# A change to a kernel

A Trainium2 kernel in raw Bass. Each change is traced through the code before it is run; then its result is given, and at the end why.

## The inputs

From the reference program:

~~~python
kernel_name = 'mk_adaln_d2_jaxref_r8_c6f0e7'
~~~

The reference program's inputs, by name, type and shape:

~~~text
L0_attn_x: float32 [1, 2048, 128]
L0_attn_delta: float32 [128, 2, 1]
L0_attn_alpha: float32 [128, 2, 1]
L0_attn_beta: float32 [128, 2, 1]
L0_attn_gamma: float32 [128, 2]
L0_attn_omega: float32 [128]
L0_ffn_norm_w: float32 [128]
L0_ffn_wq: float32 [128, 2048]
L0_ffn_keys: float32 [8, 32, 2, 128]
L0_ffn_expert_down: float32 [1024, 128]
L0_ffn_expert_up: float32 [1024, 128]
L0_c: float32 [1, 128]
L0_wmod: float32 [128, 768]
L1_attn_W_qkv: float32 [128, 384]
L1_attn_b_qkv: float32 [384]
L1_attn_ln_w: float32 [128]
L1_attn_ln_b: float32 [128]
L1_ffn_wqkv: float32 [2, 128, 1536]
L1_ffn_q_scale: float32 [2, 64]
L1_ffn_k_scale: float32 [2, 64]
L1_ffn_wo: float32 [2, 512, 128]
L1_ffn_ln_g: float32 [2, 128]
L1_ffn_ln_b: float32 [2, 128]
L1_ffn_w1: float32 [2, 128, 682]
L1_ffn_b1: float32 [2, 682]
L1_ffn_w2: float32 [2, 341, 128]
L1_ffn_b2: float32 [2, 128]
L1_c: float32 [1, 128]
L1_wmod: float32 [128, 768]
~~~

## The kernel

This version passes the check below. Parts that the changes do not touch are left out, as marked.

~~~python
from contextlib import ExitStack
import numpy as np
import concourse.bass as bass
from concourse import mybir
from concourse.alu_op_type import AluOpType as ALU
ACT = mybir.ActivationFunctionType
AX_X = mybir.AxisListType.X
F32 = mybir.dt.float32
BF16 = mybir.dt.bfloat16
P = 128
T = 2048
D = 128
TILE = 128
NT = T // TILE
CH = 512
NC = T // CH
CT = CH // TILE
EPS = 1e-5
EH, NK, TOPK = 8, 32, 16
NE = NK * NK
EB = NE // P
CAND = sum(TOPK // (i + 1) for i in range(TOPK))
SPAN = 32
LAYERS, H, DH, WIN = 2, 8, 64, 64
INNER = H * DH
QK_SCALE = 8.0
KEYS = WIN + TILE
HID = D * 4 * 2 // 3
HB = [(0, P), (P, P), (2 * P, HID - 2 * P)]
MASKED = -1e37
LOWEST = -3.0e38
def build(nc, x, delta, alpha, beta, gamma, omega, norm_w, wq, keys, e_down, e_up, c0, wmod0,
          w_qkv, b_qkv, ln_w, ln_b, wqkv, q_scale, k_scale, wo, ln_g, ln_bb, w1, b1, w2, b2,
          c1, wmod1, rotary, out):
    with ExitStack() as ctx:
        def sb(name, shape, dt=F32):
            return ctx.enter_context(nc.sbuf_tensor(name, shape, dt))
        def sem(name):
            return ctx.enter_context(nc.semaphore(name))
        PS = ctx.enter_context(nc.psum_tensor("PS", [P, 8 * CH], F32))
        def bank(b, n=CH):
            return PS[:, b * CH:b * CH + n]
        arena = sb("arena", [P, 9 * NE])
        def carve(start, *shape):
            n = int(np.prod(shape))
            v = arena[:, start:start + n]
            return v.rearrange("p (a b) -> p a b", a=shape[0]) if len(shape) == 2 else v
        x_tok = sb("x_tok", [P, NT, D])
# ... lines 49 to 51 left out
        ZB = sb("ZB", [P, 1 + T])
        ident = sb("ident", [P, P])
        ident_bf = sb("ident_bf", [P, P], BF16)
# ... lines 55 to 65 left out
        rotL = sb("rotL", [P, NT, 4 * DH])
        flat = rotL[:, :, :].rearrange("p a b -> p (a b)")
# ... lines 68 to 77 left out
        wqkv_s = sb("wqkv_s", [P, LAYERS, 3 * INNER])
        wo_s = sb("wo_s", [P, LAYERS, INNER // P, D])
        w1_s = sb("w1_s", [P, LAYERS, 2 * HID])
        w2_s = sb("w2_s", [P, LAYERS, 3, D])
        b1_s = sb("b1_s", [P, LAYERS, 6])
# ... lines 83 to 95 stand in the diff
            counted.extend(made)
            return made
        ld_x, ld_mod, ld_w0, ld_w1, ld_early, ld_late = (
# ... lines 99 to 101 left out
        pool_step, dve_step = sem("pool_step"), sem("dve_step")
        CD, CA, CB, CG, CO, CN, CBQ, CBK, CLW, CLB, CC = 0, 2, 4, 6, 8, 9, 10, 11, 12, 13, 14
# ... lines 104 to 122 left out
        for l in range(LAYERS):
# ... lines 124 to 128 left out
            for j, s in enumerate((q_scale, k_scale)):
                row = s[l:l + 1, :]
# ... lines 131 to 137 left out
        xT_ps, xT_done, tr_ps, tr_done = count("xT_ps xT_done tr_ps tr_done")
        fold_ps, fold_done, rot_ready = count("fold_ps fold_done rot_ready")
        cen_ready, sq_ready, var_ready, ln_ready = count("cen_ready sq_ready var_ready ln_ready")
        rstd_ready, nrm_ready, aff_ready = count("rstd_ready nrm_ready aff_ready")
        y_ready, silu_ready, x1_done = count("y_ready silu_ready x1_done")
# ... lines 143 to 157 stand in the diff
        ysum, silu_s = carve(2 * CH, 2, CH), carve(4 * CH, 2, CH)
        xn = sb("xn", [P, 2, TILE])
        sims = sb("sims", [P, 2, 2 * EH * NK])
        rest = sb("rest", [P, 2 * EH, NK])
        srt = sb("srt", [P, 2 * EH, TOPK])
        cand = sb("cand", [P, EH, CAND])
        cand2 = sb("cand2", [P, EH, CAND])
# ... lines 165 to 171 stand in the diff
        q1 = sb("q1", [P, 2, TILE])
        k1 = sb("k1", [P, 2, TILE])
        v1 = sb("v1", [P, 2, D])
        sc = sb("sc", [P, 2, TILE + SPAN])
        sq2 = carve(0 * NE, 2 * INNER)
        ss = sb("ss", [P, 2 * H])
        lnss = sb("lnss", [P, 2 * H])
        rr = sb("rr", [P, 2 * H])
# ... lines 180 to 195 stand in the diff
        hh = carve(3 * CH, 3, CH)
        fin = carve(4 * NE, 2, CH)
        def turns(eng, base, ahead, step):
            looped = (NT - ahead) // 2
            with eng.Fori(0, looped) as p:
                for u in range(2):
                    step(2 * p + (base + u), u, (2 * p + u) * TILE, NT)
            for t in range(2 * looped, NT):
                step(base + t, t % 2, t * TILE, NT - 1 - t)
# ... lines 205 to 207 left out
        def plain(eng):
            eng.sem_inc(passed, 1)
        def cols_at(buf, off, n, rows=slice(0, P)):
            return buf[rows, bass.ds(off, n)]
        def place(h):
            return (h % 2) * (H // 2) + h // 2
# ... lines 214 to 219 stand in the diff
            for s in counted:
                sp.sem_inc(s, START)
            sp.dma_start(x_tok[:, :, :], x[0].rearrange("(n p) d -> p n d", p=P)).then_inc(ld_x, 16)
# ... lines 223 to 240 left out
            for c in range(NC):
                sp.wait_ge(fin_out, START + c + 1)
                sp.dma_start(o_v[:, c * CT:(c + 1) * CT, :], x_tok[:, c * CT:(c + 1) * CT, :]).then_inc(stored, 16)
# ... lines 244 to 247 left out
        def _(pool):
            n = [0]
            def step(ins):
                n[0] += 1
                ins.then_inc(pool_step, 1)
                pool.wait_ge(pool_step, n[0])
# ... lines 254 to 257 left out
            step(nc.gpsimd.memset(ema[:, :], 0.0))
            step(nc.gpsimd.affine_select(out=ident[:, :], in_=ident[:, :], compare_op=ALU.not_equal, fill=1.0,
                                         base=0, pattern=[[-1, P]], channel_multiplier=1))
            nc.gpsimd.tensor_tensor(center[:, :], center[:, :], ident[:, :], ALU.add).then_inc(const_ready, 1)
            nc.gpsimd.memset(band[:, :], 1.0)
# ... lines 263 to 273 stand in the diff
            step(nc.gpsimd.affine_select(out=own, in_=own, compare_op=ALU.is_ge, fill=0.0,
                                         base=SPAN - 1, pattern=[[-1, P]], channel_multiplier=1))
# ... lines 276 to 287 stand in the diff
                                              rscale[:, l:l + 1, :].to_broadcast([P, NT, 4 * DH]), ALU.mult)
                ins.then_inc(rot_ready, 1)
            def pair_sums(t, u, off, left):
                pool.wait_ge(sim_ready, t + (START + 1))
                for h in range(EH):
                    pool.wait_ge(kept_ready, t * EH + (START + h - 3))
                    a = sims[:, u, h * NK:(h + 1) * NK].unsqueeze(2).to_broadcast([P, NK, NK])
                    b = sims[:, u, (EH + h) * NK:(EH + h + 1) * NK].unsqueeze(1).to_broadcast([P, NK, NK])
                    nc.gpsimd.tensor_tensor(sums[:, h % 4, :].rearrange("p (a b) -> p a b", a=NK), a, b,
                                            ALU.add).then_inc(sum_ready, 1)
            turns(pool, 0, 0, pair_sums)
            pool.wait_ge(ld_late, N_LATE)
            pool.wait_ge(ld_w1, N_W1)
            pool.wait_ge(fold_ps, START + 1)
            for l in range(LAYERS):
# ... lines 303 to 315 stand in the diff
            for dst, src in small[0:EARLY]:
                act.dma_start(dst, src, allow_slow_non_contiguous=True).then_inc(ld_early, 16)
            for c in range(NC):
                act.wait_ge(xT_ps, START + c + 1)
                A.copy(XT[:, c * CH:(c + 1) * CH], bank(c)).then_inc(xT_done, 1)
# ... lines 321 to 326 left out
            def norm(k, dst, scale, bias, free=None):
# ... lines 328 to 330 left out
                for u in range(2):
                    act.wait_ge(var_ready, k + (START + u + 1))
                    act.wait_ge(nrm_ready, k + (START + u - 1))
                    A.activation(rstd[:, u, :], bank(2 + u), ACT.Ln, bias=eps_c[:, 0:1]).then_inc(ln_ready, 1)
                for u in range(2):
                    act.wait_ge(ln_ready, k + (START + u + 1))
                    A.activation(rstd[:, u, :], rstd[:, u, :], ACT.Exp, scale=-0.5).then_inc(rstd_ready, 1)
                for u in range(2):
# ... lines 339 to 341 left out
                    A.activation(dst(u), nrm[:, u, :], ACT.Identity, scale=scale, bias=bias).then_inc(aff_ready, 1)
# ... lines 343 to 345 left out
            for g in range(7):
# ... lines 347 to 349 left out
                A.copy(dst, bank(4 + g % 2).rearrange("p (a b) -> p a b", a=4)).then_inc(tr_done, 1)
            act.wait_ge(fold_ps, START + 1)
            A.copy(fold[:, :], bank(6)).then_inc(fold_done, 1)
# ... lines 353 to 385 left out
            A.copy(xn[:, 1, :], HT[:, TILE:2 * TILE]).then_inc(xn_ready, 1)
# ... lines 387 to 397 left out
            def copy_hc(t, u, off):
                act.wait_ge(qkv_ps, t + (START - 1))
                plain(act)
                A.copy(hc[:, u, :], cols_at(HT, off, TILE)).then_inc(hc_ready, 1)
            def bias_qk(t, u):
# ... lines 403 to 405 left out
                A.activation(k1[:, u, :], bank(u)[:, TILE:2 * TILE], ACT.Identity,
                             bias=cols[:, CBK:CBK + 1]).then_inc(qk_ready, 1)
            act.wait_ge(aff_ready, START + 3 * NC)
            A.copy(hc[:, 0, :], HT[:, 0:TILE]).then_inc(hc_ready, 1)
            A.copy(hc[:, 1, :], HT[:, TILE:2 * TILE]).then_inc(hc_ready, 1)
            bias_qk(0, 0)
            def band_attend(t, u, off, left):
# ... lines 413 to 418 left out
                A.copy(cols_at(HT, off, TILE), bank(4 + u, TILE)).then_inc(ctx_done, 1)
# ... lines 420 to 423 left out
            for l in range(LAYERS):
                base = NT * l
                act.wait_ge(*((za_done, START + NC * l) if l else (aff_ready, START + 5 * NC)))
                def shifted(t, u, off):
                    act.wait_ge(v2_ps, t + (START - 1))
                    plain(act)
                    A.copy(hc[0:DH, u, :], cols_at(ZA, off + 1, TILE, slice(0, DH)))
                    A.copy(hc[DH:P, u, :], cols_at(ZA, off, TILE, slice(DH, P))).then_inc(hs_ready, 1)
# ... lines 432 to 440 stand in the diff
                    act.wait_ge(lnss_ready, t + (START + 1))
                    act.wait_ge(rotq_ready, t + START)
                    act.wait_ge(rotk_ready, t + START)
# ... lines 444 to 464 stand in the diff
                inv_norms(base)
# ... lines 466 to 472 stand in the diff
                    copy_pT(t)
                    if left >= 1:
                        copy_kT(t + 1, 1 - u)
# ... lines 476 to 485 stand in the diff
                        shifted(t + 3, 1 - u, off + 3 * TILE)
                turns(act, base, 3, attend)
                chunk_pairs(act, 5 + l, lambda k, c: norm(k, lambda u: cols_at(HT, (c + u) * CH, CH),
                                                          cols[:, CLG + l:CLG + l + 1], cols[:, CLBB + l:CLBB + l + 1]))
                with act.Fori(NC * l, NC * (l + 1)) as c:
                    for b, (o, m) in enumerate(HB):
                        act.wait_ge(up_ps, c * 3 + (START + b + 1))
                        act.wait_ge(hh_ready, c * 3 + (START + b - 2))
                        A.activation(gate[0:m, b, :], PS[0:m, (5 + b % 2) * CH:(6 + b % 2) * CH], ACT.Gelu,
                                     bias=b1_s[0:m, l, 3 + b:4 + b]).then_inc(gate_ready, 1)
                if l < LAYERS - 1:
                    exp_and_ln()
            for c in range(NC):
                act.wait_ge(finT_ps, START + c + 1)
                A.copy(x_tok[:, c * CT:(c + 1) * CT, :], bank(c % 2).rearrange("p (a b) -> p a b", a=CT)).then_inc(fin_out, 1)
        @block.tensor
        def _(pe):
            def mm(o, w, m, start=True, stop=True):
                return nc.tensor.matmul(o, w, m, start=start, stop=stop)
            def add(o, w, m, start=False):
                return nc.tensor.matmul(o, w, m, start=start, stop=True, skip_group_check=True)
# ... lines 507 to 544 left out
            ins.then_inc(fold_ps, 1)
# ... lines 546 to 558 left out
            def hidden(t, u):
                pe.wait_ge(gelu_ready, t + START)
                for e in range(EB):
                    ins = mm(PS[:, 2 * CH + e * P:2 * CH + (e + 1) * P], downT[:, e * P:(e + 1) * P], xn[:, u, :])
                ins.then_inc(hid_ps, 1)
            def weights(t):
# ... lines 565 to 571 stand in the diff
                        pe.wait_ge(kept_used, t * EH + (START + EH))
                        pe.sem_inc(weightT_ps, 1)
            def experts_out(t, u):
# ... lines 575 to 593 left out
            pe.wait_ge(x2_done, START + NT)
# ... lines 595 to 609 left out
            def context(t, u):
# ... lines 611 to 615 left out
                add(o[:, 0:SPAN], v1[:, 1 - u, :], sc[:, u, TILE:TILE + SPAN]).then_inc(ctx_ps, 1)
# ... lines 617 to 625 left out
            pe.wait_ge(ctx_done, START + NT)
# ... lines 627 to 630 left out
            for l in range(LAYERS):
                base = NT * l
                def project_qk(t, u):
                    pe.wait_ge(hs_ready, t + (START + 1))
                    pe.wait_ge(qT_ready, t + START)
                    pe.wait_ge(kT_ready, t + START)
# ... lines 637 to 643 stand in the diff
                    pe.wait_ge(rotk_ready, t + (START + 1))
                    pe.wait_ge(sq2_ready, t + (START + 1))
                    for g in range(H):
                        ins = nc.tensor.transpose(PS[:, 4 * CH + g * P:4 * CH + (g + 1) * P], ra[:, g * P:(g + 1) * P], ident[:, :])
# ... lines 648 to 692 stand in the diff
                project_qk(base, 0)
                turn_qk(base)
                masked_scores(base, 0, mask0_bf)
                project_qk(base + 1, 1)
# ... lines 697 to 713 stand in the diff
                    pe.wait_ge(aff_ready, START + (6 + l) * NC)
                    hn = cols_at(HT, (c - NC * l) * CH, CH)
                    for b, (o, m) in enumerate(HB):
# ... lines 717 to 721 left out
                        mm(PS[0:m, (5 + b % 2) * CH:(6 + b % 2) * CH], w1_s[:, l, HID + o:HID + o + m], hn).then_inc(up_ps, 1)
# ... lines 723 to 735 left out
        def _(dve):
            V = nc.vector
            n = [0]
            def step(ins):
                n[0] += 1
                ins.then_inc(dve_step, 1)
                dve.wait_ge(dve_step, n[0])
# ... lines 743 to 750 left out
            for op, s, b in ((ALU.mult, 1, ALU.max), (ALU.mult, 0, None)):
                for l in range(2):
                    for j in (2, 5):
# ... lines 754 to 756 left out
                        else:
                            ins = V.tensor_tensor(mod[:, o:o + 1], mod[:, o:o + 1], sgn[:, o:o + 1], op)
# ... lines 759 to 767 left out
            def norm(k):
                for u in range(2):
                    dve.wait_ge(rstd_ready, k + (START + u + 1))
                    dve.wait_ge(aff_ready, k + (START + u - 1))
                    V.tensor_tensor(nrm[:, u, :], bank(u), rstd[:, u, :], ALU.mult).then_inc(nrm_ready, 1)
            chunk_pairs(dve, 0, lambda k, c: norm(k))
            def ema_scan(c):
# ... lines 775 to 786 left out
                V.scalar_tensor_tensor(out=ysum[:, u, :], in0=scan2[:, :], scalar=ema[:, 3:4], in1=ysum[:, u, :],
                                       op0=ALU.mult, op1=ALU.add).then_inc(y_ready, 1)
            def ema_out(c):
                dve.wait_ge(silu_ready, START + c + 1)
                xt = XT[:, c * CH:(c + 1) * CH]
                V.scalar_tensor_tensor(out=xt, in0=silu_s[:, c % 2, :], scalar=mod[:, 2:3], in1=xt,
                                       op0=ALU.mult, op1=ALU.add).then_inc(x1_done, 1)
# ... lines 794 to 798 left out
            def rms(k, c):
                norm(k)
                for u in range(2):
                    dve.wait_ge(rms_ready, c + (START + u + 1))
                    V.scalar_tensor_tensor(out=cols_at(HT, (c + u) * CH, CH), in0=h2[:, u, :], scalar=cols[:, CN:CN + 1],
# ... lines 804 to 810 stand in the diff
                dve.wait_ge(eout_ps, t + START)
                V.tensor_tensor(hidw[:, :], PS[:, 4 * CH:6 * CH], gelu_s[:, u, :], ALU.mult).then_inc(hidw_ready, 1)
            def residual(t, u, off):
                dve.wait_ge(eout_ps, t + (START + 1))
                xt = cols_at(XT, off, TILE)
                V.scalar_tensor_tensor(out=xt, in0=bank(6 + u, TILE), scalar=mod[:, 5:6], in1=xt,
                                       op0=ALU.mult, op1=ALU.add).then_inc(x2_done, 1)
            def peer(t, u, off, left, first=False):
                done = [0]
                def link(ins):
                    done[0] += 1
                    ins.then_inc(dve_step, 1)
                    dve.wait_ge(dve_step, t * PER + (before + done[0]))
                    if not first:
                        plain(dve)
                dve.wait_ge(sim_ready, t + (START + 1))
# ... lines 827 to 871 stand in the diff
            peer(0, 0, 0, NT, first=True)
            peer(1, 1, TILE, NT)
            with dve.Fori(1, NT // 2) as p:
# ... lines 875 to 882 left out
            def bias_v(t, u):
                dve.wait_ge(qkv_ps, t + (START + 1))
                dve.wait_ge(ctx_ps, t + START)
                V.tensor_tensor(v1[:, u, :], bank(6 + u, TILE), bv_b[:, :], ALU.add).then_inc(v_ready, 1)
            bias_v(0, 0)
            def band_attend(t, u, off, left):
                dve.wait_ge(score_ps, t + (START + 1))
                V.scalar_tensor_tensor(out=sc[:, u, :], in0=bank(2 + u, TILE + SPAN), scalar=1.0 / float(np.sqrt(D * SPAN)),
                                       in1=band[:, :], op0=ALU.mult, op1=ALU.mult).then_inc(score_ready, 1)
# ... lines 892 to 894 left out
            def norm_out(k, c):
                norm(k)
                for u in range(2):
                    dve.wait_ge(aff_ready, k + (START + u + 1))
                    xt = cols_at(XT, (c + u) * CH, CH)
                    V.scalar_tensor_tensor(out=xt, in0=h2[:, u, :], scalar=mod[:, 8:9], in1=xt,
                                           op0=ALU.mult, op1=ALU.add).then_inc(x3_done, 1)
            chunk_pairs(dve, 3, norm_out)
            chunk_pairs(dve, 4, lambda k, c: norm(k))
            for l in range(LAYERS):
                base = NT * l
                dve.wait_ge(rot_ready, START + l + 1)
                q4 = PS[:, 4 * CH:6 * CH].rearrange("p (j h d) -> p j h d", j=2, h=H)
# ... lines 908 to 924 stand in the diff
                    dve.wait_ge(sq2_ready, t + (START + 1))
                    V.tensor_reduce(ss[:, :], sq2[:, :].rearrange("p (g d) -> p g d", d=DH), AX_X, ALU.add).then_inc(sssum_ready, 1)
# ... lines 927 to 929 left out
                    v = ra[:, 0:INNER].rearrange("p (g d) -> p g d", d=DH)
                    V.tensor_tensor(v, v, rr[:, 0:H].unsqueeze(2).to_broadcast([P, H, DH]), ALU.mult).then_inc(rotq_ready, 1)
                def copy_qT(t):
# ... lines 933 to 971 stand in the diff
                turns(dve, base, 2, attend)
                def shift(k, c):
                    for u in range(2):
                        off = (c + u) * CH
                        dve.wait_ge(cen_ready, k + (START + u - 1))
                        V.tensor_copy(zs[0:DH, u, :], cols_at(ZB, off + 1, CH, slice(0, DH)))
                        V.tensor_copy(zs[DH:P, u, :], cols_at(ZB, off, CH, slice(DH, P))).then_inc(zs_ready, 1)
                    norm(k)
                chunk_pairs(dve, 5 + l, shift)
                with dve.Fori(NC * l, NC * (l + 1)) as c:
                    off = (c - NC * l) * CH
                    dve.wait_ge(down_ps, c + START)
                    for b, (o, m) in enumerate(HB):
                        dve.wait_ge(gate_ready, c * 3 + (START + b + 1))
                        V.scalar_tensor_tensor(out=hh[0:m, b, :], in0=PS[0:m, (3 + b % 2) * CH:(4 + b % 2) * CH],
                                               scalar=b1_s[0:m, l, b:b + 1], in1=gate[0:m, b, :],
                                               op0=ALU.add, op1=ALU.mult).then_inc(hh_ready, 1)
                    dve.wait_ge(down_ps, c + (START + 1))
                    V.scalar_tensor_tensor(out=cols_at(ZA, off + 1, CH), in0=bank(7), scalar=cols[:, CB2 + l:CB2 + l + 1],
                                           in1=cols_at(ZB, off + 1, CH), op0=ALU.add, op1=ALU.add).then_inc(za_done, 1)
            for c in range(NC):
                dve.wait_ge(finT_ps, START + c - 1)
                V.scalar_tensor_tensor(out=fin[:, c % 2, :], in0=ZA[:, c * CH + 1:(c + 1) * CH + 1], scalar=mod[:, 11:12],
                                       in1=XT[:, c * CH:(c + 1) * CH], op0=ALU.mult, op1=ALU.add).then_inc(fin_ready, 1)
def rotary_tables():
# ... lines 997 to 1002 left out
    base = (half + f(0.4 * DH)) / f(1.4 * DH)
    power = (t - f(T // 2)) / f(WIN // 2)
    scale = np.power(base[None, :], power[:, None]).astype(f)
    scale = np.concatenate([scale, scale], -1)
# ... lines 1007 to 1027 left out
~~~

## The check

Each version is built for the chip and then run in the instruction-level simulator with its race detector on. The run must end, and the outputs must be finite and agree with the reference within bounds. A version can fail by a data race, a semaphore race, a deadlock, NaN or inf, wrong values, a read of memory that it has not written, or a refusal by the build. The simulator fills memory that was never written with NaN and refuses most reads of bytes that still belong to an earlier tile.

## Change 1, to the kernel above

~~~diff
--- before.py
+++ after.py
@@ -83,13 +83,13 @@
         rot_s = sb("rot_s", [P, NT, 4 * DH])
         rscale = sb("rscale", [P, LAYERS, 4 * DH])
         band = sb("band", [P, P + SPAN])
-        mask_bf = sb("mask_bf", [P, KEYS], BF16)
-        mask0_bf = sb("mask0_bf", [P, KEYS], BF16)
+        mask_bf = sb("mask_bf", [P, KEYS + WIN], BF16)
+        mask0_bf = sb("mask0_bf", [P, KEYS + WIN], BF16)
         sq_s = sb("sq_s", [P, 2, CH])
         rstd = sb("rstd", [P, 2, CH])
         nrm = sb("nrm", [P, 2, CH])
         h2 = sb("h2", [P, 2, CH])
-        START = 4
+        START = 8
         counted = []
         def count(names):
             made = [sem(n) for n in names.split()]
@@ -143,15 +143,15 @@
         h2sq_ready, ms_ready, rmsln_ready, rms_ready, xn_done = count("h2sq_ready ms_ready rmsln_ready rms_ready xn_done")
         xn_ready, sim_ps, sim_ready, hid_ps, gelu_ready = count("xn_ready sim_ps sim_ready hid_ps gelu_ready")
         weightT_ps, hidw_ready, eout_ps, x2_done = count("weightT_ps hidw_ready eout_ps x2_done")
-        sum_ready, kept_ready, kept_used = count("sum_ready kept_ready kept_used")
+        sum_ready, kept_ready, kept_used, thr_ready = count("sum_ready kept_ready kept_used thr_ready")
         hc_ready, qkv_ps, qk_ready, v_ready = count("hc_ready qkv_ps qk_ready v_ready")
         score_ps, score_ready, ctx_ps, ctx_done, x3_done = count("score_ps score_ready ctx_ps ctx_done x3_done")
         hs_ready, qk2_ps, v2_ps, v2_ready, sq2_ready, ss_ready = count("hs_ready qk2_ps v2_ps v2_ready sq2_ready ss_ready")
         lnss_ready, r_ready, rot1_ready, rotq_ready, rotk_ready = count("lnss_ready r_ready rot1_ready rotq_ready rotk_ready")
         ra_ready, sssum_ready, mx_ready, rinv_ready = count("ra_ready sssum_ready mx_ready rinv_ready")
         qkT_ps, qT_ready, kT_ready, sim2_ps, max_ready, p_ready = count("qkT_ps qT_ready kT_ready sim2_ps max_ready p_ready")
-        pT_ps, pT_ready, pTw_ready, pv_ps, o_ready = count("pT_ps pT_ready pTw_ready pv_ps o_ready")
-        oT_ps, oT_ready, wo_ps, zb_done = count("oT_ps oT_ready wo_ps zb_done")
+        pT_ps, pT_ready, pTo_ready, pTw_ready, pv_ps, pn_ready = count("pT_ps pT_ready pTo_ready pTw_ready pv_ps pn_ready")
+        kw_ready, vw_ready, oT_ready, wo_ps, zb_done = count("kw_ready vw_ready oT_ready wo_ps zb_done")
         zs_ready, up_ps, gate_ready, hh_ready, down_ps, za_done = count("zs_ready up_ps gate_ready hh_ready down_ps za_done")
         fin_ready, finT_ps, fin_out = count("fin_ready finT_ps fin_out")
         scan1, scan2 = carve(0, CH), carve(CH, CH)
@@ -165,7 +165,8 @@
         top = sb("top", [P, EH, TOPK])
         thr = sb("thr", [P, EH])
         sums = carve(0, 4, NE)
-        kept = carve(4 * NE, 2, NE)
+        tok = x_tok[:, :, :].rearrange("p a b -> p (a b)")
+        kept = [v[:, i * NE:(i + 1) * NE] for v, m in ((arena[:, 4 * NE:6 * NE], 2), (flat, 4), (tok, 2)) for i in range(m)]
         gelu_s = carve(6 * NE, 2, NE)
         hidw = carve(8 * NE, NE)
         hc = sb("hc", [P, 2, TILE])
@@ -180,16 +181,16 @@
         ra = carve(1 * NE, 2 * INNER)
         rb = carve(2 * NE, 2 * INNER)
         qT = sb("qT", [P, H // 2, TILE])
-        kT = sb("kT", [P, 2, H // 2, TILE])
-        v2 = sb("v2", [P, 2, INNER])
+        kT = sb("kT", [P, 2, H // 2, WIN + KEYS])
+        v2 = carve(6 * NE + 3 * H * WIN, INNER)
+        vw = sb("vw", [P, 2, INNER])
         mx = sb("mx", [P, H])
         nmx = sb("nmx", [P, H])
-        pr = sb("pr", [P, WIN + H * KEYS])
+        pr = carve(6 * NE, H // 2, 2 * KEYS)
         rsum = sb("rsum", [P, H])
         rinv = sb("rinv", [P, H])
         pT = carve(3 * NE, H, TILE)
-        pTw = carve(4 * NE, H, TILE)
-        o_s = carve(5 * NE, INNER)
+        pTw = carve(4 * NE, H // 2, TILE)
         oT = carve(5 * NE + INNER, INNER // P, TILE)
         zs = carve(3 * NE, 2, CH)
         gate = carve(0, 3, CH)
@@ -214,6 +215,8 @@
         def scores_of(h):
             o = (place(h) // 2) * CH + (place(h) % 2) * KEYS
             return PS[:, o:o + KEYS]
+        def keys_of(row, odd):
+            return row[:, 0:KEYS] if odd else row[:, WIN:WIN + KEYS]
         block = ctx.enter_context(nc.Block())
         @block.sync
         def _(sp):
@@ -263,11 +266,11 @@
             nc.gpsimd.memset(mask_bf[:, :], 0.0)
             nc.gpsimd.memset(k1[:, :, :], 0.0)
             nc.gpsimd.memset(v1[:, :, :], 0.0)
-            nc.gpsimd.memset(kT[:, 1, :, :], 0.0)
-            nc.gpsimd.memset(v2[:, 1, :], 0.0)
+            nc.gpsimd.memset(kT[:, 0, :, 0:WIN], 0.0)
+            nc.gpsimd.memset(kT[:, 0, :, KEYS:KEYS + WIN], 0.0)
+            nc.gpsimd.memset(vw[:, 0, :], 0.0)
             nc.gpsimd.memset(ZA[:, 0:1], 0.0)
-            nc.gpsimd.memset(ZB[:, 0:1], 0.0)
-            step(nc.gpsimd.memset(pr[:, 0:WIN], 0.0))
+            step(nc.gpsimd.memset(ZB[:, 0:1], 0.0))
             own = band[:, 0:P]
             step(nc.gpsimd.affine_select(out=own, in_=own, compare_op=ALU.is_ge, fill=0.0,
                                          base=0, pattern=[[1, P]], channel_multiplier=-1))
@@ -276,12 +279,15 @@
             prev = band[:, P:P + SPAN]
             step(nc.gpsimd.affine_select(out=prev, in_=prev, compare_op=ALU.is_ge, fill=0.0,
                                          base=SPAN - 1 - P, pattern=[[-1, SPAN]], channel_multiplier=1))
-            step(nc.gpsimd.affine_select(out=mask_bf[:, :], in_=mask_bf[:, :], compare_op=ALU.is_ge, fill=MASKED,
+            m, m0 = mask_bf[:, 0:KEYS], mask0_bf[:, 0:KEYS]
+            step(nc.gpsimd.affine_select(out=m, in_=m, compare_op=ALU.is_ge, fill=MASKED,
                                          base=WIN, pattern=[[-1, KEYS]], channel_multiplier=1))
-            step(nc.gpsimd.affine_select(out=mask_bf[:, :], in_=mask_bf[:, :], compare_op=ALU.is_ge, fill=MASKED,
+            step(nc.gpsimd.affine_select(out=m, in_=m, compare_op=ALU.is_ge, fill=MASKED,
                                          base=0, pattern=[[1, KEYS]], channel_multiplier=-1))
-            step(nc.gpsimd.affine_select(out=mask0_bf[:, :], in_=mask_bf[:, :], compare_op=ALU.is_ge, fill=MASKED,
+            step(nc.gpsimd.affine_select(out=m0, in_=m, compare_op=ALU.is_ge, fill=MASKED,
                                          base=-WIN, pattern=[[1, KEYS]], channel_multiplier=0))
+            nc.gpsimd.tensor_copy(mask_bf[:, KEYS:KEYS + WIN], mask_bf[:, 0:WIN])
+            nc.gpsimd.tensor_copy(mask0_bf[:, KEYS:KEYS + WIN], mask0_bf[:, 0:WIN])
             nc.gpsimd.tensor_copy(ident_bf[:, :], ident[:, :]).then_inc(masks_ready, 1)
             def rotary_table(l):
                 ins = nc.gpsimd.tensor_tensor(rotL[:, :, :], rot_s[:, :, :],
@@ -303,13 +309,32 @@
                 if l:
                     pool.wait_ge(rot1_ready, START + NT * l)
                 rotary_table(l)
-                def scale_k(t, u, off, left):
+                def scale_k(t):
                     pool.wait_ge(ra_ready, t + (START + 1))
                     pool.wait_ge(r_ready, t + (START + 1))
                     v = ra[:, INNER:2 * INNER].rearrange("p (g d) -> p g d", d=DH)
                     nc.gpsimd.tensor_tensor(v, v, rr[:, H:2 * H].unsqueeze(2).to_broadcast([P, H, DH]),
                                             ALU.mult).then_inc(rotk_ready, 1)
-                turns(pool, NT * l, 0, scale_k)
+                def keep_window(t, u):
+                    pool.wait_ge(kT_ready, t + (START + 1))
+                    nc.gpsimd.tensor_copy(kT[0:DH, 1 - u, :, KEYS:KEYS + WIN], kT[0:DH, u, :, TILE:KEYS])
+                    nc.gpsimd.tensor_copy(kT[DH:P, 1 - u, :, 0:WIN], kT[DH:P, u, :, TILE:KEYS]).then_inc(kw_ready, 1)
+                def keep_values(t, u):
+                    pool.wait_ge(v2_ready, t + (START + 1))
+                    nc.gpsimd.tensor_copy(vw[0:WIN, 1 - u, :], v2[WIN:P, :])
+                    nc.gpsimd.tensor_copy(vw[WIN:P, 1 - u, :], v2[WIN:P, :]).then_inc(vw_ready, 1)
+                base = NT * l
+                scale_k(base)
+                keep_window(base, 0)
+                scale_k(base + 1)
+                keep_values(base, 0)
+                def attend(t, u, off, left):
+                    if left >= 1:
+                        keep_window(t + 1, 1 - u)
+                        keep_values(t + 1, 1 - u)
+                    if left >= 2:
+                        scale_k(t + 2)
+                turns(pool, base, 2, attend)
         @block.scalar
         def _(act):
             A = nc.scalar
@@ -432,9 +457,10 @@
                 def squares(t):
                     act.wait_ge(rot1_ready, t + (START + 1))
                     A.activation(sq2[:, :], PS[:, 4 * CH:6 * CH], ACT.Square).then_inc(sq2_ready, 1)
-                def copy_v(t, u):
+                def copy_v(t):
                     act.wait_ge(v2_ps, t + (START + 1))
-                    A.copy(v2[:, u, :], bank(6)).then_inc(v2_ready, 1)
+                    act.wait_ge(vw_ready, t + START)
+                    A.copy(v2[:, :], bank(6)).then_inc(v2_ready, 1)
                 def inv_norms(t):
                     act.wait_ge(ss_ready, t + (START + 1))
                     A.activation(lnss[:, :], ss[:, :], ACT.Ln).then_inc(lnss_ready, 1)
@@ -444,21 +470,20 @@
                     A.activation(rr[:, :], lnss[:, :], ACT.Exp, scale=-0.5).then_inc(r_ready, 1)
                 def copy_kT(t, u):
                     act.wait_ge(qkT_ps, t + (START + 1))
-                    A.copy(kT[:, u, :, :], bank(5).rearrange("p (a b) -> p a b", a=H // 2)).then_inc(kT_ready, 1)
+                    A.copy(kT[:, u, :, WIN:KEYS], bank(5).rearrange("p (a b) -> p a b", a=H // 2)).then_inc(kT_ready, 1)
                 def exps(t):
-                    act.wait_ge(max_ready, t + (START + 1))
-                    for h in range(H):
-                        ins = A.activation(pr[:, WIN + h * KEYS:WIN + (h + 1) * KEYS], scores_of(h), ACT.Exp,
-                                           scale=QK_SCALE, bias=nmx[:, place(h):place(h) + 1],
-                                           accum_out=rsum[:, h:h + 1])
-                        if h % 4 == 3:
-                            ins.then_inc(p_ready, 1)
+                    for j in range(2):
+                        act.wait_ge(max_ready, 2 * t + (START + j + 1))
+                        for h in range(j, H, 2):
+                            ins = A.activation(pr[:, h // 2, j * KEYS:(j + 1) * KEYS], scores_of(h), ACT.Exp, scale=QK_SCALE, bias=nmx[:, place(h):place(h) + 1],
+                                               accum_out=rsum[:, place(h):place(h) + 1])
+                        ins.then_inc(p_ready, 1)
                 def copy_pT(t):
-                    act.wait_ge(pT_ps, t + (START + 1))
-                    A.copy(pT[:, :, :], PS[:, 0:2 * CH].rearrange("p (a b) -> p a b", a=H)).then_inc(pT_ready, 1)
+                    act.wait_ge(pT_ps, 3 * t + (START + 1))
+                    A.copy(pT[:, 0:H // 2, :], bank(0).rearrange("p (a b) -> p a b", b=TILE)).then_inc(pT_ready, 1)
                 def copy_oT(t):
-                    act.wait_ge(oT_ps, t + (START + 1))
-                    A.copy(oT[:, :, :], bank(7).rearrange("p (a b) -> p a b", a=INNER // P)).then_inc(oT_ready, 1)
+                    act.wait_ge(pv_ps, t + (START + 1))
+                    A.copy(oT[:, :, :], bank(6).rearrange("p (a b) -> p a b", a=INNER // P)).then_inc(oT_ready, 1)
                 shifted(base, 0, 0)
                 shifted(base + 1, 1, TILE)
                 squares(base)
@@ -466,7 +491,7 @@
                 copy_kT(base, 0)
                 exps(base)
                 squares(base + 1)
-                copy_v(base, 0)
+                copy_v(base)
                 inv_norms(base + 1)
                 shifted(base + 2, 0, 2 * TILE)
                 def attend(t, u, off, left):
@@ -476,10 +501,10 @@
                     copy_oT(t)
                     if left >= 1:
                         exps(t + 1)
+                    if left >= 1:
+                        copy_v(t + 1)
                     if left >= 2:
                         squares(t + 2)
-                    if left >= 1:
-                        copy_v(t + 1, 1 - u)
                     if left >= 2:
                         inv_norms(t + 2)
                     if left >= 3:
@@ -565,7 +590,7 @@
                 for h in range(EH):
                     pe.wait_ge(kept_ready, t * EH + (START + h + 1))
                     for e in range(EB):
-                        ins = add(PS[:, 4 * CH + e * P:4 * CH + (e + 1) * P], kept[:, h % 2, e * P:(e + 1) * P],
+                        ins = add(PS[:, 4 * CH + e * P:4 * CH + (e + 1) * P], kept[h][:, e * P:(e + 1) * P],
                                   ident[:, :], start=(h == 0 and e % 4 == 0))
                     ins.then_inc(kept_used, 1)
                     if h == EH - 1:
@@ -637,7 +662,7 @@
                     mm(bank(4), hc[:, u, :], wqkv_s[:, l, 0:INNER])
                     mm(bank(5), hc[:, u, :], wqkv_s[:, l, INNER:2 * INNER]).then_inc(qk2_ps, 1)
                 def project_v(t, u):
-                    pe.wait_ge(o_ready, t + START)
+                    pe.wait_ge(oT_ready, t + START)
                     mm(bank(6), hc[:, u, :], wqkv_s[:, l, 2 * INNER:3 * INNER]).then_inc(v2_ps, 1)
                 def turn_qk(t):
                     pe.wait_ge(rotq_ready, t + (START + 1))
@@ -648,45 +673,46 @@
                     ins.then_inc(qkT_ps, 1)
                 def masked_scores(t, u, m):
                     pe.wait_ge(pT_ready, t + START)
+                    pe.wait_ge(pTo_ready, t + START)
                     pe.wait_ge(pTw_ready, t + START)
                     for h in range(H):
-                        add(scores_of(h), ident_bf[:, :], m[:, :], start=(place(h) % 2 == 0))
+                        add(scores_of(h), ident_bf[:, :], keys_of(m, h % 2), start=(place(h) % 2 == 0))
                     pe.wait_ge(qT_ready, t + (START + 1))
                     pe.wait_ge(kT_ready, t + (START + 1))
-                    for h in range(H):
-                        rows = slice(DH * (h % 2), DH * (h % 2) + DH)
-                        add(scores_of(h)[:, 0:WIN], qT[rows, h // 2, :], kT[rows, 1 - u, h // 2, WIN:TILE])
-                        ins = add(scores_of(h)[:, WIN:KEYS], qT[rows, h // 2, :], kT[rows, u, h // 2, :])
-                    ins.then_inc(sim2_ps, 1)
+                    pe.wait_ge(kw_ready, t + START)
+                    for j in range(2):
+                        for h in range(j, H, 2):
+                            rows = slice(DH * j, DH * j + DH)
+                            ins = add(scores_of(h), qT[rows, h // 2, :], keys_of(kT[rows, u, h // 2, :], j))
+                        ins.then_inc(sim2_ps, 1)
                 def turn_p(t):
-                    for h in range(H):
-                        if h % 4 == 0:
-                            pe.wait_ge(p_ready, 2 * t + (START + h // 4 + 1))
-                            if h == 0:
-                                pe.wait_ge(p_ready, 2 * t + (START + 2))
-                        o = WIN + h * KEYS
-                        nc.tensor.transpose(PS[:, h * P:(h + 1) * P], pr[:, o + WIN:o + KEYS], ident[:, :])
-                        ins = nc.tensor.transpose(PS[:, 2 * CH + h * P:2 * CH + (h + 1) * P], pr[:, o - WIN:o + WIN], ident[:, :])
-                    ins.then_inc(pT_ps, 1)
+                    for j in range(3):
+                        if j < 2:
+                            pe.wait_ge(pn_ready, 2 * t + (START + j + 1))
+                        for g in range(H // 2):
+                            o = (0, TILE + 2 * WIN, TILE)[j]
+                            ins = nc.tensor.transpose(bank(j)[:, g * P:(g + 1) * P], pr[:, g, o:o + P], ident[:, :])
+                        ins.then_inc(pT_ps, 1)
                 def weigh_v(t, u):
-                    pe.wait_ge(pT_ready, t + (START + 1))
+                    pe.wait_ge(v2_ready, t + (START + 1))
+                    pe.wait_ge(vw_ready, t + START)
+                    for j in range(2):
+                        pe.wait_ge((pT_ready, pTo_ready)[j], t + (START + 1))
+                        for g in range(H // 2):
+                            h = 2 * g + j
+                            add(bank(6)[DH * j:DH * j + DH, g * P:(g + 1) * P], v2[:, h * DH:(h + 1) * DH],
+                                pT[:, (H // 2) * j + g, :], start=(g == 0))
                     pe.wait_ge(pTw_ready, t + (START + 1))
-                    pe.wait_ge(v2_ready, t + (START + 1))
-                    for h in range(H):
-                        o = bank(6)[:, h * DH:(h + 1) * DH]
-                        add(o, pT[:, h, :], v2[:, u, h * DH:(h + 1) * DH], start=(h == 0))
-                    for h in range(H):
-                        o = bank(6)[:, h * DH:(h + 1) * DH]
-                        ins = add(o, pTw[WIN:P, h, :], v2[WIN:P, 1 - u, h * DH:(h + 1) * DH])
+                    for j in range(2):
+                        rows = slice(WIN * j, WIN * j + WIN)
+                        for g in range(H // 2):
+                            h = 2 * g + j
+                            ins = add(bank(6)[DH * j:DH * j + DH, g * P:(g + 1) * P], vw[rows, u, h * DH:(h + 1) * DH],
+                                      pTw[rows, g, :])
                     ins.then_inc(pv_ps, 1)
-                def turn_o(t):
-                    pe.wait_ge(o_ready, t + (START + 1))
-                    pe.wait_ge(zb_done, t + START)
-                    for g in range(INNER // P):
-                        ins = nc.tensor.transpose(bank(7)[:, g * P:(g + 1) * P], o_s[:, g * P:(g + 1) * P], ident[:, :])
-                    ins.then_inc(oT_ps, 1)
                 def project_o(t):
                     pe.wait_ge(oT_ready, t + (START + 1))
+                    pe.wait_ge(zb_done, t + START)
                     for g in range(INNER // P):
                         ins = mm(bank(7, TILE), wo_s[:, l, g, :], oT[:, g, :], g == 0, g == INNER // P - 1)
                     ins.then_inc(wo_ps, 1)
@@ -697,17 +723,15 @@
                 project_v(base, 0)
                 def attend(t, u, off, left):
                     turn_p(t)
+                    weigh_v(t, u)
                     if left >= 1:
                         turn_qk(t + 1)
-                    weigh_v(t, u)
-                    if left >= 1:
                         masked_scores(t + 1, 1 - u, mask_bf)
-                    turn_o(t)
                     if left >= 2:
                         project_qk(t + 2, u)
+                    project_o(t)
                     if left >= 1:
                         project_v(t + 1, 1 - u)
-                    project_o(t)
                 turns(pe, base, 2, attend)
                 chunk_pairs(pe, 5 + l, lambda k, c: norm(k, lambda u: zs[:, u, :], (zs_ready, c + NC * l)))
                 with pe.Fori(NC * l, NC * (l + 1)) as c:
@@ -804,7 +828,7 @@
                                            in1=rstd[:, u, :], op0=ALU.mult, op1=ALU.mult).then_inc(xn_done, 1)
             chunk_pairs(dve, 1, rms)
             before = n[0]
-            PER = 8
+            PER = 13
             def hidden_weights(t, u):
                 dve.wait_ge(weightT_ps, t + (START + 1))
                 dve.wait_ge(gelu_ready, t + (START + 1))
@@ -827,45 +851,52 @@
                 if not first:
                     plain(dve)
                 s = sims[:, u, :].rearrange("p (g k) -> p g k", k=NK)
-                G = range(2 * EH)
-                for g in G:
-                    ins = V.max(srt[:, g, 0:8], s[:, g, :])
-                link(ins)
-                for g in G:
-                    ins = V.match_replace(out=rest[:, g, :], in_to_replace=srt[:, g, 0:8], in_values=s[:, g, :],
-                                          imm_value=LOWEST)
-                link(ins)
-                for g in G:
-                    ins = V.max(srt[:, g, 8:16], rest[:, g, :])
-                link(ins)
+                def stages(n, *ops):
+                    due = [None, None]
+                    for i, op in enumerate(ops):
+                        for lot in range(2):
+                            if due[lot] is not None:
+                                dve.wait_ge(dve_step, t * PER + (before + due[lot]))
+                                if not first:
+                                    plain(dve)
+                            for g in range(lot * n // 2, (lot + 1) * n // 2):
+                                ins = op(g)
+                            done[0] += 1
+                            ins.then_inc(dve_step, 1)
+                            due[lot] = done[0]
+                    dve.wait_ge(dve_step, t * PER + (before + done[0]))
+                    if not first:
+                        plain(dve)
+                stages(2 * EH,
+                       lambda g: V.max(srt[:, g, 0:8], s[:, g, :]),
+                       lambda g: V.match_replace(out=rest[:, g, :], in_to_replace=srt[:, g, 0:8], in_values=s[:, g, :],
+                                                 imm_value=LOWEST),
+                       lambda g: V.max(srt[:, g, 8:16], rest[:, g, :]))
                 A, B = srt[:, 0:EH, :], srt[:, EH:2 * EH, :]
                 o = 0
                 for i in range(5):
                     m = TOPK // (i + 1)
                     V.tensor_tensor(cand[:, :, o:o + m], A[:, :, i:i + 1].to_broadcast([P, EH, m]), B[:, :, 0:m], ALU.add)
                     o += m
-                for i in range(5, 8):
-                    V.tensor_tensor(cand[:, :, o:o + 2], A[:, :, i:i + 1].to_broadcast([P, EH, 2]), B[:, :, 0:2], ALU.add)
-                    o += 2
+                V.tensor_tensor(cand[:, :, o:o + 6].rearrange("p h (i j) -> p h i j", j=2),
+                                A[:, :, 5:8].unsqueeze(3).to_broadcast([P, EH, 3, 2]),
+                                B[:, :, 0:2].unsqueeze(2).to_broadcast([P, EH, 3, 2]), ALU.add)
+                o += 6
                 link(V.tensor_tensor(cand[:, :, o:CAND], A[:, :, 8:16], B[:, :, 0:1].to_broadcast([P, EH, 8]), ALU.add))
-                for h in range(EH):
-                    ins = V.max(top[:, h, 0:8], cand[:, h, :])
-                link(ins)
-                for h in range(EH):
-                    ins = V.match_replace(out=cand2[:, h, :], in_to_replace=top[:, h, 0:8], in_values=cand[:, h, :],
-                                          imm_value=LOWEST)
-                link(ins)
-                for h in range(EH):
-                    ins = V.max(top[:, h, 8:16], cand2[:, h, :])
-                link(ins)
-                link(V.tensor_scalar(thr[:, :], top[:, :, TOPK - 1], 0.0, None, ALU.max))
+                stages(EH,
+                       lambda h: V.max(top[:, h, 0:8], cand[:, h, :]),
+                       lambda h: V.match_replace(out=cand2[:, h, :], in_to_replace=top[:, h, 0:8], in_values=cand[:, h, :],
+                                                 imm_value=LOWEST),
+                       lambda h: V.max(top[:, h, 8:16], cand2[:, h, :]))
+                V.tensor_scalar(thr[:, :], top[:, :, TOPK - 1], 0.0, None, ALU.max).then_inc(thr_ready, 1)
                 assert done[0] == PER
                 if not first:
                     hidden_weights(t - 1, 1 - u)
+                dve.wait_ge(thr_ready, t + (START + 1))
                 for h in range(EH):
                     dve.wait_ge(sum_ready, t * EH + (START + h + 1))
-                    dve.wait_ge(kept_used, t * EH + (START + h - 1))
-                    V.scalar_tensor_tensor(out=kept[:, h % 2, :], in0=sums[:, h % 4, :], scalar=thr[:, h:h + 1],
+                    dve.wait_ge(kept_used, t * EH + (START + h + 1 - EH))
+                    V.scalar_tensor_tensor(out=kept[h], in0=sums[:, h % 4, :], scalar=thr[:, h:h + 1],
                                            in1=sums[:, h % 4, :], op0=ALU.is_ge, op1=ALU.mult).then_inc(kept_ready, 1)
                 if not first:
                     residual(t - 1, 1 - u, off - TILE)
@@ -908,17 +939,20 @@
                 a4 = ra[:, :].rearrange("p (j h d) -> p j h d", j=2, h=H)
                 b4 = rb[:, :].rearrange("p (j h d) -> p j h d", j=2, h=H)
                 hd = DH // 2
-                def rotate(t, nt):
-                    dve.wait_ge(qk2_ps, t + (START + 1))
-                    dve.wait_ge(qkT_ps, t + START)
+                def rotate(t, nt, halves=(0, 1)):
+                    if 0 in halves:
+                        dve.wait_ge(qk2_ps, t + (START + 1))
+                        dve.wait_ge(qkT_ps, t + START)
                     tab = rotL[:, bass.ds(nt, 1), :].rearrange("p a (s j d) -> p (a s) j d", s=2, j=2)
-                    for j in range(2):
+                    for j in halves:
                         V.tensor_tensor(a4[:, j], q4[:, j], tab[:, 0, j:j + 1, :].to_broadcast([P, H, DH]), ALU.mult)
                         V.tensor_tensor(b4[:, j, :, 0:hd], q4[:, j, :, hd:DH],
                                         tab[:, 1, j:j + 1, 0:hd].to_broadcast([P, H, hd]), ALU.mult)
                         ins = V.tensor_tensor(b4[:, j, :, hd:DH], q4[:, j, :, 0:hd],
                                               tab[:, 1, j:j + 1, hd:DH].to_broadcast([P, H, hd]), ALU.mult)
-                    ins.then_inc(rot1_ready, 1)
+                    if 1 in halves:
+                        ins.then_inc(rot1_ready, 1)
+                def add_parts(t):
                     dve.wait_ge(rot1_ready, t + (START + 1))
                     V.tensor_tensor(ra[:, :], ra[:, :], rb[:, :], ALU.add).then_inc(ra_ready, 1)
                 def scale_q(t):
@@ -933,39 +967,55 @@
                     dve.wait_ge(qkT_ps, t + (START + 1))
                     V.tensor_copy(qT[:, :, :], bank(4).rearrange("p (a b) -> p a b", a=H // 2)).then_inc(qT_ready, 1)
                 def maxima(t):
-                    dve.wait_ge(sim2_ps, t + (START + 1))
-                    s = PS[:, 0:4 * CH].rearrange("p (b c) -> p b c", c=CH)[:, :, 0:2 * KEYS].rearrange("p b (e k) -> p b e k", k=KEYS)
-                    V.tensor_reduce(mx[:, :].rearrange("p (b e) -> p b e", e=2), s, AX_X, ALU.max).then_inc(mx_ready, 1)
-                    dve.wait_ge(mx_ready, t + (START + 1))
-                    V.tensor_scalar(nmx[:, :], mx[:, :], -QK_SCALE, None, ALU.mult).then_inc(max_ready, 1)
-                def copy_pTw(t):
-                    dve.wait_ge(pT_ps, t + (START + 1))
-                    V.tensor_copy(pTw[WIN:P, :, :], PS[WIN:P, 2 * CH:4 * CH].rearrange("p (a b) -> p a b", a=H)).then_inc(pTw_ready, 1)
-                def normalise(t):
-                    dve.wait_ge(p_ready, 2 * t + (START + 2))
-                    V.reciprocal(rinv[:, :], rsum[:, :]).then_inc(rinv_ready, 1)
-                    dve.wait_ge(rinv_ready, t + (START + 1))
-                    dve.wait_ge(pv_ps, t + (START + 1))
-                    V.tensor_tensor(o_s[:, :].rearrange("p (h d) -> p h d", d=DH), bank(6).rearrange("p (h d) -> p h d", d=DH),
-                                    rinv[:, :].unsqueeze(2).to_broadcast([P, H, DH]), ALU.mult).then_inc(o_ready, 1)
+                    for j in range(2):
+                        dve.wait_ge(sim2_ps, 2 * t + (START + j + 1))
+                        s = PS[:, 2 * j * CH:(2 * j + 2) * CH].rearrange("p (b c) -> p b c", c=CH)[:, :, 0:2 * KEYS]
+                        V.tensor_reduce(mx[:, 4 * j:4 * j + 4].rearrange("p (b e) -> p b e", e=2),
+                                        s.rearrange("p b (e k) -> p b e k", k=KEYS), AX_X, ALU.max).then_inc(mx_ready, 1)
+                        dve.wait_ge(mx_ready, 2 * t + (START + j + 1))
+                        V.tensor_scalar(nmx[:, 4 * j:4 * j + 4], mx[:, 4 * j:4 * j + 4], -QK_SCALE, None,
+                                        ALU.mult).then_inc(max_ready, 1)
+                def copy_pT(t):
+                    dve.wait_ge(pT_ps, 3 * t + (START + 2))
+                    V.tensor_copy(pT[:, H // 2:H, :], bank(1).rearrange("p (a b) -> p a b", b=TILE)).then_inc(pTo_ready, 1)
+                    dve.wait_ge(pT_ps, 3 * t + (START + 3))
+                    V.tensor_copy(pTw[:, :, :], bank(2).rearrange("p (a b) -> p a b", b=TILE)).then_inc(pTw_ready, 1)
+                def normalise(t, j):
+                    dve.wait_ge(p_ready, 2 * t + (START + j + 1))
+                    V.reciprocal(rinv[:, 4 * j:4 * j + 4], rsum[:, 4 * j:4 * j + 4]).then_inc(rinv_ready, 1)
+                    dve.wait_ge(rinv_ready, 2 * t + (START + j + 1))
+                    for h in range(j, H, 2):
+                        p_h = pr[:, h // 2, j * KEYS:(j + 1) * KEYS]
+                        ins = V.tensor_scalar(p_h, p_h, rinv[:, place(h):place(h) + 1], None, ALU.mult)
+                    ins.then_inc(pn_ready, 1)
                 def residual(t, off):
                     dve.wait_ge(wo_ps, t + (START + 1))
                     V.tensor_tensor(cols_at(ZB, off + 1, TILE), bank(7, TILE), cols_at(ZA, off + 1, TILE), ALU.add).then_inc(zb_done, 1)
                 rotate(base, 0)
+                add_parts(base)
                 scale_q(base)
                 copy_qT(base)
                 maxima(base)
+                normalise(base, 0)
                 rotate(base + 1, 1)
+                normalise(base, 1)
+                add_parts(base + 1)
                 scale_q(base + 1)
                 def attend(t, u, off, left):
-                    copy_pTw(t)
+                    copy_pT(t)
                     if left >= 1:
                         copy_qT(t + 1)
-                    normalise(t)
-                    if left >= 1:
                         maxima(t + 1)
                     if left >= 2:
-                        rotate(t + 2, t + (2 - base))
+                        rotate(t + 2, t + (2 - base), (0,))
+                    if left >= 1:
+                        normalise(t + 1, 0)
+                    if left >= 2:
+                        rotate(t + 2, t + (2 - base), (1,))
+                    if left >= 1:
+                        normalise(t + 1, 1)
+                    if left >= 2:
+                        add_parts(t + 2)
                     residual(t, off)
                     if left >= 2:
                         scale_q(t + 2)
~~~

### Trace

1. The hunks in order.
 - The masks widen to KEYS + WIN = 256 columns. START goes from 4 to 8.
 - New counted semaphores are thr_ready, pTo_ready, pn_ready, kw_ready and vw_ready. o_ready and oT_ps go.
 - `kept` becomes eight slots: two in the arena (4*NE to 6*NE), four in `flat`, two in `tok`, a view of x_tok.
 - kT, v2, vw, pr and pTw are laid out anew; o_s goes. `keys_of` is new.
 - Pool: memsets, mask copies, `keep_window`, `keep_values`, a new layer loop.
 - ACT: copy_v, copy_kT, exps by parity, copy_pT of bank 0, copy_oT from bank 6.
 - PE: `kept[h]`, masked_scores, turn_p, weigh_v with transposed output in bank 6; turn_o goes.
 - DVE: `stages`, PER = 13, thr_ready, the kept_used wait at `h + 1 - EH`, rotate in halves, normalise on pr.

2. Key layout. With odd = 0, `keys_of` gives columns 64:256, own keys then window; with odd = 1 it gives 0:192, window then own. The masks hold window 0:64, own 64:192 and a window copy 192:256. `keep_window` writes rows 0:64 at 192:256 and rows 64:128 at 0:64, both from 128:192, the last 64 own keys. For tile 0, Pool zeroes both windows in slot 0. The layouts agree.

3. pr is [4, 384] at 6*NE, so 1536 words, and v2 starts at 6*NE + 1536 and ends at 8*NE. An even head holds own keys at 0:128 and window at 128:192; an odd head holds window at 192:256 and own at 256:384. turn_p reads from 0, 256 and 128, which matches. In pTw, rows 0:64 are even-head windows and rows 64:128 odd-head windows, and vw holds the previous last 64 values on both row halves. This closes.

4. Can keep_window(t) overwrite slot 1-u while masked_scores(t-1) reads it? It waits kT_ready for t, ACT waited qkT_ps for t, and PE issues turn_qk(t) after masked_scores(t-1). The Trainium skill's TensorE page says matmuls complete in program order. vw slot 1-u was last read by weigh_v(t-1); v2_ready for t follows v2_ps for t, which PE issues after it. Closed.

5. Bank 6 in weigh_v: j = 0 writes partitions 0:64 and j = 1 writes 64:128, each with start only at g = 0. The zero regions are bank × quadrants, so neither clears the other. The window products add afterwards. project_v(t+1) waits oT_ready for t. Closed for the accumulation flags. The 64-row products at rows 0 and 64 write different quadrants of bank 6.

6. Counts. `stages` makes 6 increments, twice, plus one link: 13 = PER. sim2_ps, p_ready, pn_ready and mx_ready rise by 2 a tile and pT_ps by 3; the waits use 2t and 3t. For t = 0, h = 0 the kept_used wait is START - 7 = 1, nonnegative with START = 8. vw_ready gains one for the prologue and 15 in turns, 16 a layer. In turns, left at t = 13 is 2 and at t = 15 is 0, so no tail call runs over. No stuck wait shows.

7. Now the borrowed space in `kept`. NE = 1024, and rotL is [P, 16, 256] = 4096 words a partition, so `flat` is exactly four slots. Slot list: h = 0, 1 arena; h = 2, 3, 4, 5 rotL; h = 6, 7 x_tok. Who else touches rotL? `rotary_table` writes `rotL[:, :, :]` on Pool and DVE rotate reads it later. Before this change, kept lay only in the arena.

8. When does rotary_table(0) run? Pool issues `turns(pool, 0, 0, pair_sums)`, then waits ld_late, ld_w1 and `fold_ps, START + 1`; for l = 0 the `if l:` wait is skipped, and rotary_table(0) follows. In the last tile, t = 15, h = 7, pair_sums waits `kept_ready, t * EH + (START + h - 3)` = 120 + 8 + 4 = 132, which says that kept[3] of this tile has been written. It says nothing of kept[4] and kept[5].

9. Does another of those waits cover it? fold_ps is incremented before PE's `hidden` is even defined, and ACT consumes it for `fold` before the expert stage, so its single count is met long before t = 15. ld_late and ld_w1 count input loads; SP's issue lines 223 to 240 are left out, and nothing printed makes those loads follow kept_used or x2_done. Pool waits on neither kept_used, weightT_ps nor x2_done between the last pair_sums and rotary_table(0).

10. The other side: DVE at t = 15 writes kept[4] into rotL words 2048:3072 once `sum_ready` reaches 120 + 8 + 5 = 133, and kept[5] at 134. Pool can meanwhile finish sums 6 and 7 and start filling all 4096 words. Kept[5] on DVE waits for Pool's sum 5, not for the table. PE reads kept[2] to kept[5] after kept_ready 131 to 134, with kept_used as its report, and Pool never looks at it. Thus DVE's writes and PE's reads stand unordered against Pool's write of the same bytes. Could DVE's wait on rot_ready help? It stands in the layer loop, after all this, and orders the table before rotate, not after kept.

11. x_tok slots: kept[6] and kept[7] are written after sims, which depend on the XT transposes; the output copies into x_tok come after finT_ps, after every layer. Those are ordered through the dependence chain.

12. Weighing: the layouts, counts and PSUM groups of the attention rewrite hold. The rotL reuse meets an unguarded Pool write at the end of the expert stage, where DVE writes kept[4] and kept[5] and PE reads four slots. It is met before any attention layer begins. Stale table values might also reach the result, but an unordered pair should be reported first. The only remaining doubt is whether an unprinted load wait holds ld_late back. The forecast is a data race on rotL.

Verdict before the run: it fails with a data race (chance of passing: 14 in 100).

### Result

The version failed with a data race.

~~~text
RaceCondition: Single-core race (core 0)
WRITE(rotL) without proper synchronization with prior op READ(rotL) which is PE instruction #1333, but this WRITE is only synchronized with PE instructions through #1300.
Prior Instruction I-2123 :  PE Matmult wait:S[kept_ready]>=131 out=[dt.float32@PS_set+2048:[[4096, 128], [1, 128]]] in=[dt.float32@ident_set:[[128, 128], [1, 128]], dt.float32@rotL_set:[[4096, 128], [1, 128]]] start_tensor_calc=False stop_tensor_calc=True tile_size=(128, 128) tile_position=(0, 0) 
Current Instruction I-323 :  PL TensorTensor wait:S[fold_ps]>=9 out=[dt.float32@rotL_set:[[4096, 128], [1, 4096]]] in=[dt.float32@rot_s_set:[[4096, 128], [1, 4096]], dt.float32@rscale_set:[[512, 128], [0, 16], [1, 256]]] op=AluOpType.mult  update:S[rot_ready]++1
~~~

## Trying a fix

Steps 8 to 10 found it. The prior PE Matmult, waiting kept_ready>=131, is t = 15, h = 2, reading kept[2] in rotL (#1333). The current Pool TensorTensor is rotary_table(0), printed with the wait fold_ps>=9 and synchronized through #1300. Pool needs the last kept_used.

~~~diff
--- before.py
+++ after.py
@@ -306,4 +306,5 @@
             pool.wait_ge(ld_w1, N_W1)
             pool.wait_ge(fold_ps, START + 1)
+            pool.wait_ge(kept_used, START + NT * EH)
             for l in range(LAYERS):
                 if l:
~~~

kept_used gains 8 a tile over 16 tiles, so START + NT * EH = 136 is its final value and follows every PE read of `kept`. Those reads follow the DVE writes through kept_ready, so both orders close. PE reaches 136 without needing the table, so the wait should end. The remaining risk is a second fault in the attention layers, which the first run never finished; their printed counts and layouts hold on a recount. Chance of passing: 84 in 100.

The patched version failed with a data race.

~~~text
RaceCondition: Serialization hazard (Pool instruction with Q7 core 0 reading SBUF partitions 64-79 then Pool instruction with Q7 core 4 reading SBUF partitions 64-79): the earlier instruction is Pool instruction #162 and engine Pool is only synchronized with Pool instructions through #160 when the current instruction issues; two Q7 cores both reading, or both writing, the same 16 SBUF partitions at the same time can corrupt data and hang the Pool engine (seen on trn2 hardware). Make the Pool engine wait for the earlier instruction's completion before it issues the current one.
Earlier instruction:
I-330 :  PL TensorCopy out=[dt.float32@kT_set+132096:[[2048, 64], [256, 4], [1, 64]]] in=[dt.float32@kT_set+131200:[[2048, 64], [256, 4], [1, 64]]]  update:S[kw_ready]++1
Current instruction:
[cut]
~~~

### A second try, on top of the first

The first fault is gone: Pool now passes rotary_table(0), and a hazard that it hid shows. The message is cut before the current instruction. I-330, #162, is the second copy of `keep_window`: its input starts at partition 64, so core 0 reads 64-79. The next Pool work is likely `scale_k(base + 1)`, a full-height multiply whose core 4 reads 64-79; it waits on ra_ready and r_ready, neither of which follows kw_ready. The change put these copies between the multiplies. `keep_values` reads rows WIN:P too, so `scale_k(t + 2)` and layer 1's rotary_table have the same slip behind it, and in the prologue it follows `scale_k(base + 1)` with no wait on rotk_ready. A wait on vw_ready closing `keep_values`, and the prologue's values kept before that multiply, cover every place.

~~~diff
--- before.py
+++ after.py
@@ -325,9 +325,10 @@
                     nc.gpsimd.tensor_copy(vw[0:WIN, 1 - u, :], v2[WIN:P, :])
                     nc.gpsimd.tensor_copy(vw[WIN:P, 1 - u, :], v2[WIN:P, :]).then_inc(vw_ready, 1)
+                    pool.wait_ge(vw_ready, t + (START + 1))
                 base = NT * l
                 scale_k(base)
                 keep_window(base, 0)
+                keep_values(base, 0)
                 scale_k(base + 1)
-                keep_values(base, 0)
                 def attend(t, u, off, left):
                     if left >= 1:
~~~

Each multiply after the copies now waits for the last of them, and queue order puts the kT copies before it. Each `keep_window` waits on kT_ready, which follows rotk_ready of the preceding multiply. The swap makes no cycle: v2_ready of tile base needs rot1_ready of base + 1, not its rotk_ready. vw_ready still gains one a tile. Left-out Pool lines and a later hidden fault are the remaining risks, along with numerical bounds. Chance of passing: 80 in 100.

The patched version passed the check.

The run confirms both patches together; the patched version was not run on a chip, and the wait and the reordering in the second patch were not tested apart. The second message is cut before its current instruction; that this is `scale_k(base + 1)` is read from Pool's program order and from the core and partitions it names. The patch cures both faults. It gives up a rotary table filled during the last expert reads, and `scale_k(base + 1)` now follows `keep_values(base, 0)` and its wait. The new `kept_used` count also covers the reads of `kept[6]` and `kept[7]`, which lie outside `rotL`. The printed code shows no other place to mend.

## Why change 1 failed

The deciding rule of the first fault, from the Trainium skill's overview, is that engines run independently and only semaphores order them. Before the change `kept` lay wholly in `arena`, so Pool needed no wait for the reads of `kept` before it filled the table. A chip could be harmed: PE may read table values as weights, or DVE may overwrite the table (not run).

The second fault is within Pool. By the Trainium skill's GPSIMD page, each Q7 core starts the next instruction when its own share is done, so queue order does not hold one core behind another. A core is counted from the operand's start partition. Before the change, Pool's layer loop held only full-height multiplies, in which each core kept its own partitions. The hazard of two cores on the same 16 partitions is real on trn2.

The trace in hindsight. Steps 8 to 10 decided the first fault: the wait of 132 covers writes up to `kept[3]`, and Pool never awaits `kept_used`. The new wait also removes the DVE overwrite in step 10.

Step 6's "left at t = 13 is 2" fits ACT, whose `turns` looks 3 ahead. With 2 ahead, as on Pool, PE and DVE, t = 13 is inside the Fori and gets `NT`, 16. The guards hold either way.

Step 9 left the load waits open because the SP lines are left out; the first result settles that they do not order this pair. Step 11 rests partly on left-out readers of `x_tok`.

The trace named no separate second fault. Step 4 weighs `keep_window` against PE's reads, and step 12 lets the attention rewrite stand. Neither compares the partition on which a Pool instruction starts with that of the Pool instructions around it. The patched version passed once that order was supplied.

To carry over. When a buffer is moved onto another tensor's storage, find the next writer of that storage and check that it is ordered, directly or through other waits, after the last read of the borrowed slots, not only after an earlier event or the writes into them. When Pool instructions start at different partitions, check too that the later of any two in which different cores both read, or both write, the same 16 partitions, or one reads what the other wrote, waits for the earlier to complete, directly or through other waits.
